# A change to a kernel

A Trainium2 kernel in raw Bass. Each change is traced through the code before it is run; then its result is given, and at the end why.

## The inputs

From the reference program:

~~~python
kernel_name = 'mk_xattn_seq_d4_seqx_r8_778f7b'
~~~

The reference program's inputs, by name, type and shape:

~~~text
x: float32 [4, 256, 256]
ctx_2048: float32 [4, 256, 256]
mask_BxS2_ik0: int32 [4, 256]
mask_Bx1xSxS2_ff0: float32 [4, 1, 256, 256]
L0_xattn_ln1_scale: float32 [256]
L0_xattn_ln1_offset: float32 [256]
L0_xattn_wq1: float32 [256, 2048]
L0_xattn_bq1: float32 [2048]
L0_xattn_wk1: float32 [256, 2048]
L0_xattn_bk1: float32 [2048]
L0_xattn_wv1: float32 [256, 2048]
L0_xattn_bv1: float32 [2048]
L0_xattn_wo1: float32 [2048, 256]
L0_xattn_bo1: float32 [256]
L0_xattn_bias_k1: float32 [1, 1, 16, 128]
L0_xattn_bias_v1: float32 [1, 1, 16, 128]
L0_xattn_ln2_scale: float32 [256]
L0_xattn_ln2_offset: float32 [256]
L0_xattn_wq2: float32 [256, 2048]
L0_xattn_bq2: float32 [2048]
L0_xattn_wk2: float32 [256, 2048]
L0_xattn_bk2: float32 [2048]
L0_xattn_wv2: float32 [256, 2048]
L0_xattn_bv2: float32 [2048]
L0_xattn_wo2: float32 [2048, 256]
L0_xattn_bo2: float32 [256]
L0_xattn_bias_k2: float32 [1, 1, 16, 128]
L0_xattn_bias_v2: float32 [1, 1, 16, 128]
L0_xattn_ln_mlp_scale: float32 [256]
L0_xattn_ln_mlp_offset: float32 [256]
L0_xattn_w_fc1: float32 [256, 1024]
L0_xattn_b_fc1: float32 [1024]
L0_xattn_w_fc2: float32 [1024, 256]
L0_xattn_b_fc2: float32 [256]
L1_xattn_q_w: float32 [256, 256]
L1_xattn_q_b: float32 [256]
L1_xattn_kv_w: float32 [256, 512]
L1_xattn_kv_b: float32 [512]
L1_xattn_out_w: float32 [256, 256]
L1_xattn_out_b: float32 [256]
L1_xattn_postnorm_w: float32 [256]
L1_xattn_mlp_w1: float32 [256, 1024]
L1_xattn_mlp_b1: float32 [1024]
L1_xattn_mlp_w2: float32 [1024, 256]
L1_xattn_mlp_b2: float32 [256]
L2_xattn_Wq: float32 [256, 256]
L2_xattn_bq: float32 [256]
L2_xattn_Wk: float32 [256, 64]
L2_xattn_bk: float32 [64]
L2_xattn_Wv: float32 [256, 64]
L2_xattn_bv: float32 [64]
L2_xattn_Wo: float32 [256, 256]
L2_xattn_bo: float32 [256]
L2_xattn_gamma: float32 [256]
L2_xattn_beta: float32 [256]
L3_xattn_q_w: float32 [256, 256]
L3_xattn_q_b: float32 [256]
L3_xattn_kv_w: float32 [256, 512]
L3_xattn_kv_b: float32 [512]
L3_xattn_out_w: float32 [256, 256]
L3_xattn_out_b: float32 [256]
L3_xattn_postnorm_w: float32 [256]
L3_xattn_mlp_w1: float32 [256, 1024]
L3_xattn_mlp_b1: float32 [1024]
L3_xattn_mlp_w2: float32 [1024, 256]
L3_xattn_mlp_b2: float32 [256]
~~~

## The kernel

This version passes the check below. Parts that the changes do not touch are left out, as marked.

~~~python
from contextlib import ExitStack
import concourse.bass as bass
from concourse import mybir
P = 128
B = 4
S = 256
D = 256
T = B * S
TT = T // P
KT = D // P
QT = S // P
H0, K0 = 16, 128
E0 = H0 * K0
F = 1024
FT = F // P
# ... lines 16 to 24 left out
def wait(eng, sem, count):
    if isinstance(count, int) and count <= 0:
        return
    eng.wait_ge(sem, count)
class Core:
    def __init__(self, nc, ctx, ins):
        self.nc, self.ctx, self.ins = nc, ctx, ins
        self.used = []
        self.x = self.sb("x_tok", [P, TT, D])
        self.xT = self.sb("xT", [P, KT, T])
        self.cT = self.sb("ctxT", [P, KT, T])
        self.c_hi, self.c_lo = None, None
        self.ident = self.sb("ident", [P, P])
        self.cols = self.sb("cols", [P, 2, P])
        self.maskrow = nc.dram_tensor("maskrow", (B, 2 * S), F32).ap()
        self.wq, self.wkv = self.sb("wq", [P, KT, D]), self.sb("wkv", [P, KT, 2 * D])
        self.bv_row = self.sb("bv_row", [P, 2 * D])
    def sb(self, name, shape, dt=F32):
        return self.ctx.enter_context(self.nc.sbuf_tensor(name, shape, dt))
# ... lines 44 to 46 left out
        ins, view = self.ins, "(t p) n -> p t n"
# ... lines 48 to 63 left out
class Stage:
    def __init__(self, core, name, holds_others):
        self.core, self.name, self.ctx, self.holds_others = core, name, ExitStack(), holds_others
        self.sems = []
# ... lines 68 to 75 left out
    def sb(self, name, shape, dt=F32):
        return self.ctx.enter_context(self.core.nc.sbuf_tensor(f"{self.name}_{name}", shape, dt))
    def psum(self, name, shape):
        return self.ctx.enter_context(self.core.nc.psum_tensor(f"{self.name}_{name}", shape, F32))
    def sem(self, name):
        self.sems.append(self.core.nc.alloc_semaphore(name=f"{self.name}_{name}"))
        return self.sems[-1]
    def slot_sems(self, name, count):
        return [self.sem(f"{name}{n}") for n in range(count)]
COLS0 = [("L0_xattn_ln1_scale", KT), ("L0_xattn_ln1_offset", KT), ("L0_xattn_bq1", H0), ("L0_xattn_bk1", H0),
# ... lines 86 to 88 left out
COLS1 = [("L0_xattn_ln2_scale", KT), ("L0_xattn_ln2_offset", KT), ("L0_xattn_bq2", H0), ("L0_xattn_bk2", H0),
         ("L0_xattn_bias_k2", H0), ("L0_xattn_bias_v2", H0), ("L3_xattn_q_b", KT), ("L3_kv_b_k", KT),
         ("L3_xattn_postnorm_w", KT), ("L3_xattn_mlp_b1", FT), ("L2_xattn_bk", 1)]
L2_BK = 64
def column_places():
    places = {}
    for n, group in enumerate((COLS0, COLS1)):
        at = 0
        for name, count in group:
            places[name] = (n, at, count)
            at += count
    return places
PLACES = column_places()
# ... lines 102 to 108 stand in the diff
        rows = st.sb("rows", [P, 2, P])
        mask_i = st.sb("mask_i", [B, S], I32)
        mask_f = st.sb("mask_f", [B, 2 * S], F32R)
        turned = st.psum("turned", [P, 4, 512])
        turned_cols = st.psum("turned_cols", [P, 2, P])
        ctx_in, rows_in, x_in = st.sem("ctx_in"), st.sem("rows_in"), st.sem("x_in")
# ... lines 115 to 148 stand in the diff
                nc.gpsimd.memset(rows[:], 0.0).then_inc(rows_zeroed, 1)
                nc.gpsimd.memset(core.ident[:], 0.0).then_inc(zeroed, 1)
# ... lines 151 to 156 stand in the diff
                pe.wait_ge(ctx_in, 32)
                for kt in range(KT):
                    for half in range(2):
# ... lines 160 to 163 left out
                        mm.then_inc(ctx_turned, 1)
                pe.wait_ge(rows_in, 16 * len(PLACES))
# ... lines 166 to 169 left out
            def _(dve):
                nc.vector.memset(mask_f[:, S:2 * S].bitcast(F32), 0.0).then_inc(masked, 1)
# ... lines 172 to 189 stand in the diff
    nc, ident = core.nc, core.ident
    with core.stage(name) as st:
        turned = st.psum("turned", [P, 4, 512])
        tile_turned = st.sem("tile_turned")
        chunks = [(kt, slice(half * 512, (half + 1) * 512)) for half in range(2) for kt in range(KT)]
# ... lines 195 to 211 left out
def norm_turn(core, name, src, ahead, norm, eps, scale, offset=None, factor=1.0):
# ... lines 213 to 215 left out
    with core.stage(name) as st:
# ... lines 217 to 221 left out
        turned = st.psum("turned", [P, 4, 512])
        stats_done, mv_done, msq_done, base_done, power_set, rstd_done, shift_done = [
            st.sem(n) for n in ("stats_done", "mv_done", "msq_done", "base_done", "power_set", "rstd_done",
                                "shift_done")]
        normed_done, sc_done, tile_turned, hi_done, flat_done = [
# ... lines 227 to 232 stand in the diff
        with nc.Block() as block:
            @block.sync
            def _(sp):
# ... lines 236 to 242 stand in the diff
                for t in range(HT):
                    if rms:
                        nc.scalar.activation(normed[:, t], src[:, t], ACT.Copy, scale=rstd[:, t:t + 1]
# ... lines 246 to 250 left out
                for n, (kt, cols) in enumerate(chunks):
                    bias = 0.0 if rms else sc[:, KT + kt:KT + kt + 1]
# ... lines 253 to 255 left out
                    nc.scalar.activation(ahead.h_hi[:, kt, cols], turned[:, n, :], ACT.Identity, bias=bias,
                                         scale=sc[:, kt:kt + 1]).then_inc(hi_done, 1)
# ... lines 258 to 263 stand in the diff
                nc.gpsimd.memset(power[:], -0.5).then_inc(power_set, 1)
                pool.wait_ge(power_set, 1)
                for half in range(2):
# ... lines 267 to 273 stand in the diff
                    tiles = range(half * HT, (half + 1) * HT)
                    for t in tiles:
# ... lines 276 to 281 left out
                    if rms:
                        nc.vector.tensor_tensor(half_of(msq, half), mean, mean, ALU.mult).then_inc(msq_done, 1)
                        dve.wait_ge(msq_done, half + 1)
                        nc.vector.scalar_tensor_tensor(out=half_of(base, half), in0=half_of(msq, half), scalar=eps,
                                                       in1=var, op0=ALU.add, op1=ALU.add).then_inc(base_done, 1)
                    else:
                        nc.vector.tensor_scalar(half_of(base, half), var, eps, None, ALU.add).then_inc(base_done, 1)
                nc.vector.tensor_scalar(sc[:, 0:KT], scale, factor, None, ALU.mult).then_inc(sc_done, 1)
                if not rms:
                    nc.vector.tensor_scalar(sc[:, KT:2 * KT], offset, factor, None, ALU.mult).then_inc(sc_done, 1)
                    dve.wait_ge(rstd_done, 1)
# ... lines 293 to 298 stand in the diff
                        nc.vector.tensor_scalar(normed[:, t, :], src[:, t, :], rstd[:, t:t + 1], None, ALU.mult
                                                ).then_inc(normed_late, 1)
# ... lines 301 to 306 stand in the diff
                    hi = ahead.h_hi[:, kt, cols].bitcast(F32)
                    if rms:
                        nc.vector.scalar_tensor_tensor(out=ahead.h_lo[:, kt, cols], in0=turned[:, n, :],
                                                       scalar=sc[:, kt:kt + 1], in1=hi, op0=ALU.mult,
# ... lines 311 to 318 left out
                if not rms:
                    for n in range(KT, 2 * KT):
                        kt, cols = chunks[n]
                        dve.wait_ge(tile_turned, n + 1)
# ... lines 323 to 332 stand in the diff
                            mm = nc.tensor.transpose(turned[:, KT * half + kt, i * P:(i + 1) * P],
                                                     normed[:, HT * half + i, kt * P:(kt + 1) * P], ident[:])
# ... lines 335 to 344 left out
NKP = NK + 1
NPAIR = H0 // 2
# ... lines 347 to 359 stand in the diff
        return [x for x in PE_STEPS[s] if x[0] == "Y" or x[0] == "G" and x[1] in self.groups(p, s)]
    def number(self, p, s, kind, n):
        before = len(self.users(p, 0)) if s else 0
        return self.ahead + self.PAIR * p + before + self.users(p, s).index((kind, n))
    def bank(self, p, s, kind, n):
        return self.users(p, s).index((kind, n)) % 2
    def of_full(self, p, s, kind, n):
        users = [x for x in PE_STEPS[s] if x[0] in "YG"]
        return self.ahead + self.PAIR * p + s * self.EVEN + users.index((kind, n))
    def qk_out(self, p, s):
# ... lines 370 to 380 stand in the diff
        self.core, self.i = core, 1
        self.h_hi, self.h_lo = st.sb("h_hi", [P, KT, T], F32R), st.sb("h_lo", [P, KT, T], F32R)
        self.wqk_raw, self.wv_raw = st.sb("wqk_raw", [P, 2, KT, K0]), st.sb("wv_raw", [P, KT, PW])
        self.wqk_hi, self.wqk_lo = [st.sb(n, [P, 2, 2, KT, K0], F32R) for n in ("wqk_hi", "wqk_lo")]
        self.wv_hi, self.wv_lo = [st.sb(n, [P, KT, PW], F32R) for n in ("wv_hi", "wv_lo")]
        self.k_hi, self.k_lo = st.sb("k_hi", [P, 2, B, NKP], F32R), st.sb("k_lo", [P, 2, B, NKP], F32R)
        self.v_hi, self.v_lo = [st.sb(n, [P, 2, TT, PW], F32R) for n in ("v_hi", "v_lo")]
        self.one = st.sb("one", [P, 1])
        self.vbias, self.bv_row = st.sb("vbias", [P, E0]), st.sb("bv_row", [P, E0])
        self.next_vbias, self.next_bv = st.sb("next_vbias", [P, PW]), st.sb("next_bv", [P, PW])
        self.bo_row = st.sb("bo_row", [P, D])
    def rows_of(self, name, i):
        flat = self.core.ins[f"L0_xattn_{name}{i}"]
# ... lines 394 to 402 stand in the diff
        if isinstance(n, int) and n * width == E0:
            return self.core.ins[f"L0_xattn_{name}{self.i + 1}"][:, 0:width]
        return self.input(name)[:, bass.ds(n * width, width)]
    def load_qk(self, sp, h, sem):
        for n, w in enumerate(("wq", "wk")):
            sp.dma_start(self.wqk_raw[:, n], self.place(w, h, K0).rearrange("(t p) n -> p t n", p=P)).then_inc(sem, 16)
    def load_v(self, sp, p, sem):
        sp.dma_start(self.wv_raw[:], self.place("wv", p, PW).rearrange("(t p) n -> p t n", p=P)).then_inc(sem, 16)
    def times_one(self, n):
        return self.one[:].broadcast_to([P, n])
    def qk_parts(self, s):
        flat = "p a t n -> p (a t n)"
        return self.wqk_raw[:].rearrange(flat), self.wqk_hi[:, s].rearrange(flat), self.wqk_lo[:, s].rearrange(flat)
# ... lines 416 to 424 stand in the diff
    def prepare_scalar(self, act, z):
        if self.i > 1:
            return
        for n, (raw, hi, _) in enumerate((self.qk_parts(0), self.v_parts())):
            act.wait_ge((z.w_in0, z.w_in1)[n], (32, 16)[n])
            self.core.nc.scalar.activation(hi, raw, ACT.Copy).then_inc(z.hi_split, 1)
    def prepare_pool(self, pool, z):
        nc = self.core.nc
        if self.i > 1:
            return
        nc.gpsimd.memset(self.one[:], 1.0)
        for n, (raw, hi, lo) in enumerate((self.qk_parts(0), self.v_parts())):
            pool.wait_ge(z.hi_split, n + 1)
            nc.gpsimd.tensor_tensor(lo, raw, hi.bitcast(F32), ALU.subtract)
def cross_attention0(core, i, w):
# ... lines 440 to 447 stand in the diff
        wo_hi, wo_lo = st.sb("wo_hi", [P, 2, D], F32R), st.sb("wo_lo", [P, 2, D], F32R)
        q_hi, q_lo = st.sb("q_hi", [P, 2, T], F32R), st.sb("q_lo", [P, 2, T], F32R)
        k_hi, k_lo, v_hi, v_lo = w.k_hi, w.k_lo, w.v_hi, w.v_lo
        v_sum = st.sb("v_sum", [P, 2, 512])
# ... lines 452 to 457 left out
        vb = st.sb("vb", [P, PW])
# ... lines 459 to 465 left out
        z = type("Semaphores", (), {n: st.sem(n) for n in sems})
        bq, bk, bkey, bv = (columns(core, name % v) for v in ("bq", "bk", "bias_k", "bias_v"))
        def pairs(eng, body):
            body(0, 0)
            with eng.Fori(0, (NPAIR - 2) // 2) as r:
                body(2 * r + 1, 1)
                body(2 * r + 2, 0)
# ... lines 473 to 487 stand in the diff
                def load_qk(h):
# ... lines 489 to 496 stand in the diff
                            load_qk(h + 2)
# ... lines 498 to 506 left out
            def _(pool):
                core.clear_used(pool)
                nc.gpsimd.memset(k_hi[:, :, :, NK:NKP].bitcast(F32), 0.0).then_inc(z.zero_set, 1)
                nc.gpsimd.memset(k_lo[:, :, :, NK:NKP].bitcast(F32), 0.0).then_inc(z.zero_set, 1)
                nc.gpsimd.tensor_copy(bk_hi[:], bkey).then_inc(z.raw_hi, 1)
                pool.wait_ge(z.raw_hi, 1)
                nc.gpsimd.tensor_tensor(bk_lo[:], bkey, bk_hi[:].bitcast(F32), ALU.subtract).then_inc(z.raw_hi, 1)
                pool.wait_ge(z.raw_hi, 2)
                def split_qk(h, s, free):
# ... lines 516 to 518 left out
                    raw, hi, lo = w.qk_parts(s)
                    nc.gpsimd.tensor_tensor(hi, raw, w.times_one(raw.shape[1]), ALU.mult).then_inc(z.wqk_split, 1)
                    pool.wait_ge(z.wqk_split, 2 * h - 1)
                    nc.gpsimd.tensor_tensor(lo, raw, hi.bitcast(F32), ALU.subtract).then_inc(z.wqk_split, 1)
                def split_v(p):
                    pool.wait_ge(z.wv_in, 16 * p)
                    wait(pool, z.turn_done, turns.v_out(p - 1))
                    raw, hi, lo = w.v_parts()
                    nc.gpsimd.tensor_tensor(hi, raw, w.times_one(raw.shape[1]), ALU.mult).then_inc(z.wv_split, 1)
                    pool.wait_ge(z.wv_split, 2 * p - 1)
                    nc.gpsimd.tensor_tensor(lo, raw, hi.bitcast(F32), ALU.subtract).then_inc(z.wv_split, 1)
                def split_o(p):
                    pool.wait_ge(z.wo_in, 16 * (p + 1))
                    if not (isinstance(p, int) and p == 0):
                        pool.wait_ge(z.turn_done, turns.of_full(p - 1, 1, "Y", B - 1) + 1)
                    raw, hi, lo = [x[:].rearrange("p h n -> p (h n)") for x in (wo_raw, wo_hi, wo_lo)]
                    nc.gpsimd.tensor_tensor(hi, raw, w.times_one(raw.shape[1]), ALU.mult).then_inc(z.wo_split, 1)
                    pool.wait_ge(z.wo_split, 2 * p + 1)
                    nc.gpsimd.tensor_tensor(lo, raw, hi.bitcast(F32), ALU.subtract).then_inc(z.wo_split, 1)
                def split_values(number, p, vs, j):
                    pool.wait_ge(z.turn_out, number + 1)
                    raw = v_sum[:, j % 2]
                    hi, lo = [x[:, vs, 2 * j:2 * j + 2].rearrange("p t d -> p (t d)") for x in (v_hi, v_lo)]
                    nc.gpsimd.tensor_tensor(hi, raw, w.times_one(512), ALU.mult).then_inc(z.v_split, 1)
                    pool.wait_ge(z.v_split, v_parts_out(p, 2 * j + 1))
                    nc.gpsimd.tensor_tensor(lo, raw, hi.bitcast(F32), ALU.subtract).then_inc(z.v_split, 1)
                def key_bias(h, s):
                    wait(pool, z.s_done, B * (h - 1))
                    for part, src in ((k_hi, bk_hi), (k_lo, bk_lo)):
                        nc.gpsimd.tensor_copy(part[:, s, :, S:NK].rearrange("p b o -> p (b o)"),
                                              src[:, bass.ds(h, 1)].bitcast(F32).broadcast_to([P, B])
# ... lines 550 to 558 stand in the diff
                    for s, h, groups, fetch in halves(p):
                        if s == 0 and fetch:
# ... lines 561 to 574 left out
            def _(act):
                def group(number, bank, h, s, g):
# ... lines 577 to 580 left out
                    if g < 2:
                        nc.scalar.activation(q_hi[:, s, g * 512:(g + 1) * 512], ps, ACT.Identity,
                                             bias=hc[:, s, 0:1]).then_inc(z.g_hi, 1)
                    else:
                        nc.scalar.activation(k_out(k_hi, s, g - 2), ps.rearrange("p (b t) -> p b t", t=S),
                                             ACT.Identity, bias=hc[:, s, 1:2]).then_inc(z.g_hi, 1)
                def step(kind, n, p, s, h):
                    u = B * h + n
                    if kind == "E":
                        act.wait_ge(z.max_done, u + 1)
                        wait(act, z.t_done, u - 1)
                        for qt in range(QT):
                            nc.scalar.activation(prob[:, n % 2, qt, 0:NK], s_ps[:, n % 2, qt, 0:NK], ACT.Exp,
                                                 bias=negmax[:, n % 2, qt:qt + 1],
# ... lines 595 to 601 left out
                    elif kind == "C":
                        act.wait_ge(z.t_done, u + 1)
                        wait(act, z.v_done, u - 1)
                        nc.scalar.activation(pT_hi[:, n % 2], t_ps[:], ACT.Copy).then_inc(z.t_hi, 1)
                    elif kind == "H":
# ... lines 607 to 613 stand in the diff
                        for kind, n in ACT_STEPS[s]:
                            if not left_out(kind, n, groups):
# ... lines 616 to 618 left out
            def _(dve):
# ... lines 620 to 631 left out
                def set_pair(p):
                    if not (isinstance(p, int) and p == 0):
                        wait(dve, z.turn_out, turns.v_out(p - 1))
                    if isinstance(p, int) and p == NPAIR:
                        dve.wait_ge(z.next_in, 32)
                        bv, bias = w.next_bv[:], w.next_vbias[:]
                    else:
                        bv, bias = (row[:, bass.ds(p * PW, PW)] for row in (w.bv_row, w.vbias))
                    nc.vector.tensor_tensor(vb[:], bv, bias, ALU.subtract).then_inc(z.pair_set, 1)
                def group(number, bank, h, s, g):
                    dve.wait_ge(z.g_hi, q_k_out(h, g))
                    ps = g_ps[:, bank]
                    if g < 2:
                        cols = slice(g * 512, (g + 1) * 512)
                        nc.vector.scalar_tensor_tensor(out=q_lo[:, s, cols], in0=ps, scalar=hc[:, s, 0:1],
                                                       in1=q_hi[:, s, cols].bitcast(F32), op0=ALU.add,
                                                       op1=ALU.subtract).then_inc(z.turn_out, 1)
                    else:
                        nc.vector.scalar_tensor_tensor(out=k_out(k_lo, s, g - 2),
                                                       in0=ps.rearrange("p (b t) -> p b t", t=S),
                                                       scalar=hc[:, s, 1:2],
# ... lines 653 to 659 stand in the diff
                                            g_ps[:, bank].rearrange("p (t d) -> p t d", d=PW),
                                            vb[:].rearrange("p (o d) -> p o d", o=1).broadcast_to([P, 2, PW]),
                        ALU.add).then_inc(z.turn_out, 1)
                def step(kind, n, p, s, h, vs):
# ... lines 664 to 685 left out
                    elif kind == "L":
                        dve.wait_ge(z.o_hi, u + 1)
                        cols = slice(n * S, (n + 1) * S)
                        nc.vector.scalar_tensor_tensor(out=oT_lo[:, s, cols], in0=o_ps[:, 0:S],
                                                       scalar=hc[:, s, 2:3],
                                                       in1=oT_hi[:, s, cols].bitcast(F32), op0=ALU.add,
                                                       op1=ALU.subtract).then_inc(z.o_lo, 1)
                    elif kind == "Y":
# ... lines 694 to 697 left out
                        xb = core.x[:, QT * n:QT * n + QT]
                        nc.vector.tensor_tensor(xb, g_ps[:, bank].rearrange("p (t d) -> p t d", d=D), xb, ALU.add
# ... lines 700 to 712 stand in the diff
                            set_head(h + 1, 1 - s)
                            dve.wait_ge(z.head_set, h + 2)
                        if s == 0 and 4 in groups:
# ... lines 716 to 721 left out
            def _(pe):
                def product(out, left, right, start=True, stop=True):
                    (a_hi, a_lo), (b_hi, b_lo) = left, right
                    nc.tensor.matmul(out, a_hi, b_hi, start=start, stop=False)
                    nc.tensor.matmul(out, a_hi, b_lo, start=False, stop=False)
                    return nc.tensor.matmul(out, a_lo, b_hi, start=False, stop=stop)
# ... lines 728 to 730 left out
                def group(number, bank, h, s, g):
# ... lines 732 to 734 left out
                    n, cols = g // 2, slice(g % 2 * 512, (g % 2 + 1) * 512)
# ... lines 736 to 740 left out
                def values(number, bank, p, j):
                    take_turn(number)
                    wait(pe, z.wv_split, 2 * p)
                    for tj in range(2):
                        tok = slice((2 * j + tj) * P, (2 * j + tj + 1) * P)
                        for kt in range(KT):
                            mm = product(g_ps[:, bank, tj * PW:(tj + 1) * PW], (c_hi[:, kt, tok], c_lo[:, kt, tok]),
                                         (w.wv_hi[:, kt], w.wv_lo[:, kt]), kt == 0, kt == KT - 1)
                    mm.then_inc(z.turn_done, 1)
                def step(kind, n, p, s, h, vs):
# ... lines 751 to 753 left out
                    if kind == "S":
                        if n == 0:
                            pe.wait_ge(z.turn_out, turns.qk_out(p, s))
# ... lines 757 to 767 left out
                    elif kind == "T":
# ... lines 769 to 771 left out
                        for kt in range(QT):
                            for qt in range(QT):
                                at = (kt * QT + qt) * P
# ... lines 775 to 777 left out
                    elif kind == "V":
# ... lines 779 to 782 left out
                        for kt in range(QT):
                            left = [x[:, vs, QT * n + kt, s * K0:(s + 1) * K0] for x in (v_hi, v_lo)]
                            right = [x[:, n % 2, kt * S:(kt + 1) * S] for x in (pT_hi, pT_lo)]
                            mm = product(o_ps[:, 0:S], left, right, kt == 0, kt == QT - 1)
                        mm.then_inc(z.v_done, 1)
                    elif kind == "Y":
# ... lines 789 to 791 left out
                        for qt in range(QT):
                            cols = slice(n * S + qt * P, n * S + (qt + 1) * P)
                            for a in range(2):
                                mm = product(g_ps[:, bank, qt * D:(qt + 1) * D], (oT_hi[:, a, cols], oT_lo[:, a, cols]),
# ... lines 796 to 813 stand in the diff
        self.w1_raw = st.sb("w1_raw", [P, 2, KT, F // 2])
        self.w1_hi, self.w1_lo = [st.sb(n, [P, 2, KT, F // 2], F32R) for n in ("w1_hi", "w1_lo")]
    def prepare_sync(self, sp, z):
        for half in range(2):
            src = self.core.ins[self.w1][:, half * (F // 2):(half + 1) * (F // 2)].rearrange("(t p) f -> p t f", p=P)
            sp.dma_start(self.w1_raw[:, half], src).then_inc((z.w_in0, z.w_in1)[half], 16)
    def prepare_scalar(self, act, z):
        for half in range(2):
            act.wait_ge((z.w_in0, z.w_in1)[half], 16)
            self.core.nc.scalar.activation(self.w1_hi[:, half], self.w1_raw[:, half], ACT.Copy).then_inc(z.hi_split, 1)
    def prepare_pool(self, pool, z):
        for half in range(2):
            pool.wait_ge(z.hi_split, half + 1)
            self.core.nc.gpsimd.tensor_tensor(self.w1_lo[:, half], self.w1_raw[:, half],
                                              self.w1_hi[:, half].bitcast(F32), ALU.subtract)
def mlp(core, name, w, b1, w2, b2, gelu, next_layer=None, out=None):
    nc, ins = core.nc, core.ins
    with core.stage(name) as st:
# ... lines 832 to 839 left out
        next_in = st.sem("next_in")
# ... lines 841 to 866 left out
                def product(out, left, right, start, stop):
                    (a_hi, a_lo), (b_hi, b_lo) = left, right
                    nc.tensor.matmul(out, a_hi, b_hi, start=start, stop=False)
                    nc.tensor.matmul(out, a_hi, b_lo, start=False, stop=False)
                    return nc.tensor.matmul(out, a_lo, b_hi, start=False, stop=stop)
# ... lines 872 to 925 left out
def norm_and_mlp(core, layer, src, w1, b1, w2, b2, gelu, next_layer=None, out=None, **norm):
# ... lines 927 to 932 left out
    def __init__(self, layer):
        self.layer, self.grouped = layer, layer == 2
        self.HD = 8 if self.grouped else 16
        self.NQ = 8 if self.grouped else 4
        self.quads = B * self.NQ
        self.kheads = 1 if self.grouped else 4
        self.NK = S if self.grouped else 2 * S
        self.NKT = self.NK // P
        self.W = 4 * self.HD
        self.VW = self.kheads * self.HD
        self.scale = self.HD ** -0.5 if self.grouped else 1.0 / self.HD
        self.MASK_ROW, self.MAX_ROW = 3 * self.HD, P - 1
def load_stacks(core, c, sp, q_stack, k_stack, q_st, k_st, i, s, q_in, k_in):
    HD = c.HD
# ... lines 947 to 957 left out
def small_projections(core, c, q_stack, k_stack, v_all, q_st, k_st, v_st, mask):
    nc, ins, L = core.nc, core.ins, c.layer
    with core.stage(f"p{L}") as st:
# ... lines 961 to 964 left out
        KM = 1 if c.grouped else KT
        KP = 64 if c.grouped else P
        q_f, q_hi, q_lo = (st.sb("q_f", [P, KT, T]), st.sb("q_hi", [P, KT, T], F32R), st.sb("q_lo", [P, KT, T], F32R))
        k_f = st.sb("k_f", [KP, KM, B, n_k, S])
        k_hi, k_lo = st.sb("k_hi", [KP, KM, B, n_k, S], F32R), st.sb("k_lo", [KP, KM, B, n_k, S], F32R)
        qk_ps, v_ps = st.psum("qk_ps", [P, 4, 512]), st.psum("v_ps", [P, 4, 512])
        mask_in, qk_done, qk_f, qk_hi, qk_lo, v_done, v_out, stored = [
            st.sem(n) for n in ("mask_in", "qk_done", "qk_f", "qk_hi", "qk_lo", "v_done", "v_out",
                                "stored")]
        ones_set, stacks_zero, v_zero, rows_in, first_in = [
            st.sem(n) for n in ("ones_set", "stacks_zero", "v_zero", "rows_in", "first_in")]
# ... lines 976 to 986 left out
        groups = [(True, m, src, half) for m in range(KM) for src in range(n_k) for half in range(2)]
# ... lines 988 to 1100 left out
def wide_projections(core, c, q_stack, k_stack, q_st, k_st, v_st, mask):
    nc, ins, L = core.nc, core.ins, c.layer
    with core.stage(f"p{L}") as st:
        KW = 64
        wq, wkv, bv_row = core.wq, core.wkv, core.bv_row
        KP = KW
        q_f, q_hi, q_lo = (st.sb("q_f", [P, KT, T]), st.sb("q_hi", [P, KT, T], F32R), st.sb("q_lo", [P, KT, T], F32R))
        k_f = st.sb("k_f", [KP, T])
        k_hi, k_lo = st.sb("k_hi", [KP, T], F32R), st.sb("k_lo", [KP, T], F32R)
        qk_ps, v_ps = st.psum("qk_ps", [P, 4, 512]), st.psum("v_ps", [P, 4, 512])
        mask_in, qk_done, qk_f, qk_hi, qk_lo, v_done, v_out = [
            st.sem(n) for n in ("mask_in", "qk_done", "qk_f", "qk_hi", "qk_lo", "v_done", "v_out")]
# ... lines 1113 to 1118 left out
        groups = [(True, 0, half) for half in range(2)] + [(False, m, half) for m in range(KT) for half in range(2)]
# ... lines 1120 to 1207 left out
def wide_attention(core, c, q_stack, k_stack, o_all, q_st, k_st, v_st, mask):
    nc, L = core.nc, c.layer
    HD, NQ, NKT, NH = c.HD, c.NQ, c.NKT, 4
# ... lines 1211 to 1230 left out
        z = type("Semaphores", (), {n: st.sem(n) for n in names})
# ... lines 1232 to 1318 left out
                def values(i, kt):
                    if kt == 0:
                        pe.wait_ge(z.exp_done, NH * (i + 1))
                        wait(pe, z.x_out, i)
                    for h in range(NH):
                        mm = nc.tensor.matmul(ox_ps[32 * h:32 * h + 32, 0], v_st[:, i, kt], probT[:, i % 2, h, kt],
                                              start=(kt == 0), stop=(kt == NKT - 1))
                    if kt == NKT - 1:
                        mm.then_inc(z.o_done, 1)
# ... lines 1328 to 1345 left out
def small_attention(core, c, q_stack, k_stack, v_all, o_all, q_st, k_st, v_st, mask):
    nc, L = core.nc, c.layer
    HD, NKT, KH = c.HD, c.NKT, c.kheads
# ... lines 1349 to 1385 left out
        z = type("Semaphores", (), {n: st.sem(n) for n in names})
# ... lines 1387 to 1546 left out
                def values(kt, i, s):
                    if kt == 0:
                        pe.wait_ge(z.exp_done, NE * (i - 2))
                        pe.wait_ge(z.v_in, i - 2)
                        wait(pe, z.o_out, i - 3)
                    for j in range(4):
                        mm = nc.tensor.matmul(o_ps[32 * j:32 * j + 32, 0:S], v_st[:, s, kt, j % KH],
                                              prob_of(s, j, kt), start=(kt == 0), stop=(kt == NKT - 1))
                    if kt == NKT - 1:
                        mm.then_inc(z.o_done, 1)
# ... lines 1557 to 1580 left out
    nc, ins = core.nc, core.ins
# ... lines 1582 to 1584 left out
        w_in, b_in, turned, t_out, x_ready, y_done, y_out = [
            st.sem(n) for n in ("w_in", "b_in", "turned", "t_out", "x_ready", "y_done", "y_out")]
# ... lines 1587 to 1629 left out
    nc, ins = core.nc, core.ins
# ... lines 1631 to 1634 left out
        rows_in, stats_done, mv_done, base_done, power_set, rstd_done, x_norm, x_scaled = [
            st.sem(n) for n in ("rows_in", "stats_done", "mv_done", "base_done", "power_set", "rstd_done", "x_norm",
                                "x_scaled")]
        next_in = st.sem("next_in")
# ... lines 1639 to 1672 left out
def small_layer(core, layer, wo, bo, out=None):
# ... lines 1674 to 1682 left out
    with core.stage(f"a{layer}", holds_others=True) as outer:
# ... lines 1684 to 1702 left out
        else:
            name = f"L{layer}_xattn_%s"
            norm_and_mlp(core, layer, a_tok, name % "mlp_w1", name % "mlp_b1", name % "mlp_w2", name % "mlp_b2",
                         ACT.Gelu_apprx_tanh, 2 if layer == 1 else None, out, norm="rms", eps=EPS,
                         scale=columns(core, name % "postnorm_w"))
def program(nc, ins, out):
    with ExitStack() as ctx:
# ... lines 1710 to 1718 stand in the diff
                              columns(core, f"L0_xattn_ln{i}_offset"), float(K0) ** -0.5)
                    cross_attention0(core, i, ahead)
# ... lines 1721 to 1726 left out
def kernel(**inputs):
# ... lines 1728 to 1731 left out
    arrays, ins = {}, {}
    for name, value in inputs.items():
        a = np.ascontiguousarray(value)
        arrays[name] = a
        ins[name] = nc.dram_tensor(name, a.shape, mybir.dt.from_np(a.dtype), kind="ExternalInput").ap()
# ... lines 1737 to 1740 left out
~~~

## The check

Each version is built for the chip and then run in the instruction-level simulator with its race detector on. The run must end, and the outputs must be finite and agree with the reference within bounds. A version can fail by a data race, a semaphore race, a deadlock, NaN or inf, wrong values, a read of memory that it has not written, or a refusal by the build. The simulator fills memory that was never written with NaN and refuses most reads of bytes that still belong to an earlier tile.

## Change 1, to the kernel above

~~~diff
--- before.py
+++ after.py
@@ -102,7 +102,7 @@
 def columns(core, name):
     n, at, count = PLACES[name]
     return core.cols[:, n, at:at + count]
-def setup(core):
+def setup(core, ahead):
     nc, ins = core.nc, core.ins
     with core.stage("setup") as st:
         c_tok = st.sb("c_tok", [P, TT, D])
@@ -115,34 +115,47 @@
         zeroed, ident_made, rows_zeroed = st.sem("zeroed"), st.sem("ident_made"), st.sem("rows_zeroed")
         cols_turned, ctx_turned, masked, mask_out = (
             st.sem("cols_turned"), st.sem("ctx_turned"), st.sem("masked"), st.sem("mask_out"))
-        ctx_out, ctx_hi = st.sem("ctx_out"), st.sem("ctx_hi")
+        ctx_hi = st.sem("ctx_hi")
+        z = type("Semaphores", (), {n: st.sem(n) for n in ("w_in0", "w_in1", "hi_split", "vrows_in")})
+        groups = [list(PLACES.items())[n * len(COLS0):][:(len(COLS0), len(COLS1))[n]] for n in range(2)]
+        def load_columns(eng, n):
+            for name, (_, at, count) in groups[n]:
+                if name.endswith("kv_b_k"):
+                    src = ins[name[:2] + "_xattn_kv_b"].rearrange("(c p two) -> c p two", p=P, two=2)[:, :, 0]
+                    eng.dma_start(rows[at:at + count, n, :], src, allow_slow_non_contiguous=True).then_inc(rows_in, 16)
+                elif name == "L2_xattn_bk":
+                    src = ins[name].rearrange("(c p) -> c p", c=1)
+                    eng.dma_start(rows[at:at + 1, n, 0:L2_BK], src).then_inc(rows_in, 16)
+                else:
+                    flat = ins[name]
+                    if len(flat.shape) == 4:
+                        flat = flat.rearrange("a b h k -> (a b h k)")
+                    eng.dma_start(rows[at:at + count, n, :], flat.rearrange("(c p) -> c p", p=P)).then_inc(rows_in, 16)
+        chunks = [(kt, slice(half * 512, (half + 1) * 512)) for kt in range(KT) for half in range(2)]
         with nc.Block() as block:
             @block.sync
             def _(sp):
                 sp.dma_start(c_tok[:], ins["ctx_2048"].rearrange("b (t p) d -> p (b t) d", p=P)).then_inc(ctx_in, 16)
                 sp.dma_start(mask_i[:], ins["mask_BxS2_ik0"]).then_inc(ctx_in, 16)
                 sp.dma_start(core.x[:], ins["x"].rearrange("b (t p) d -> p (b t) d", p=P)).then_inc(x_in, 16)
+                ahead.load_qk(sp, 0, z.w_in0)
+                ahead.load_v(sp, 0, z.w_in1)
+                sp.wait_ge(rows_zeroed, 1)
+                load_columns(sp, 1)
+                ahead.load_first_rows(sp, 1, z.vrows_in)
                 sp.wait_ge(masked, 2)
                 sp.dma_start(core.maskrow, mask_f[:].bitcast(F32)).then_inc(mask_out, 16)
                 sp.wait_ge(mask_out, 16)
                 sp.wait_ge(x_in, 16)
+                sp.wait_ge(z.vrows_in, 32)
             @block.scalar
             def _(act):
                 act.wait_ge(rows_zeroed, 1)
-                for name, (n, at, count) in PLACES.items():
-                    if name.endswith("kv_b_k"):
-                        src = ins[name[:2] + "_xattn_kv_b"].rearrange("(c p two) -> c p two", p=P, two=2)[:, :, 0]
-                        act.dma_start(rows[at:at + count, n, :], src, allow_slow_non_contiguous=True
-                                      ).then_inc(rows_in, 16)
-                    elif name == "L2_xattn_bk":
-                        src = ins[name].rearrange("(c p) -> c p", c=1)
-                        act.dma_start(rows[at:at + 1, n, 0:L2_BK], src).then_inc(rows_in, 16)
-                    else:
-                        flat = ins[name]
-                        if len(flat.shape) == 4:
-                            flat = flat.rearrange("a b h k -> (a b h k)")
-                        act.dma_start(rows[at:at + count, n, :], flat.rearrange("(c p) -> c p", p=P)
-                                      ).then_inc(rows_in, 16)
+                load_columns(act, 0)
+                for n, (kt, cols) in enumerate(chunks):
+                    act.wait_ge(ctx_turned, n + 1)
+                    nc.scalar.activation(core.c_hi[:, kt, cols], turned[:, n, :], ACT.Copy).then_inc(ctx_hi, 1)
+                ahead.prepare_scalar(act, z)
             @block.gpsimd
             def _(pool):
                 core.clear_used(pool)
@@ -151,6 +164,7 @@
                 pool.wait_ge(zeroed, 1)
                 nc.gpsimd.affine_select(out=core.ident[:], in_=core.ident[:], compare_op=ALU.not_equal, fill=1.0,
                                         base=0, pattern=[[-1, P]], channel_multiplier=1).then_inc(ident_made, 1)
+                ahead.prepare_pool(pool, z)
             @block.tensor
             def _(pe):
                 pe.wait_ge(ident_made, 1)
@@ -172,18 +186,11 @@
                 dve.wait_ge(ctx_in, 32)
                 nc.vector.tensor_scalar(mask_f[:, 0:S], mask_i[:], 0.0, MASKED, ALU.is_equal, ALU.mult
                                         ).then_inc(masked, 1)
-                for kt in range(KT):
-                    for half in range(2):
-                        dve.wait_ge(ctx_turned, 2 * kt + half + 1)
-                        nc.vector.tensor_copy(core.cT[:, kt, half * 512:(half + 1) * 512],
-                                              turned[:, 2 * kt + half, :]).then_inc(ctx_out, 1)
-                dve.wait_ge(ctx_out, 2 * KT)
-                for kt in range(KT):
-                    nc.vector.tensor_copy(core.c_hi[:, kt], core.cT[:, kt]).then_inc(ctx_hi, 1)
-                for kt in range(KT):
-                    dve.wait_ge(ctx_hi, kt + 1)
-                    nc.vector.tensor_tensor(core.c_lo[:, kt], core.cT[:, kt], core.c_hi[:, kt].bitcast(F32),
+                for n, (kt, cols) in enumerate(chunks):
+                    dve.wait_ge(ctx_hi, n + 1)
+                    nc.vector.tensor_tensor(core.c_lo[:, kt, cols], turned[:, n, :], core.c_hi[:, kt, cols].bitcast(F32),
                                             ALU.subtract)
+                    nc.vector.tensor_copy(core.cT[:, kt, cols], turned[:, n, :])
                 dve.wait_ge(cols_turned, 1)
                 nc.vector.tensor_copy(core.cols[:], turned_cols[:])
 def turn(core, name, src):
@@ -227,6 +234,7 @@
             st.sem(n) for n in ("normed_done", "sc_done", "tile_turned", "hi_done", "flat_done")]
         normed_late, flat_late = st.sem("normed_late"), st.sem("flat_late")
         z = type("Semaphores", (), {n: st.sem(n) for n in ("w_in0", "w_in1", "rows_in", "hi_split")})
+        front = FrontParts(st, core, ahead) if ahead.has_front() else None
         chunks = [(kt, slice(half * 512, (half + 1) * 512)) for half in range(2) for kt in range(KT)]
         def half_of(t, half):
             return t[:, half * HT:(half + 1) * HT]
@@ -236,7 +244,11 @@
                 ahead.prepare_sync(sp, z)
             @block.scalar
             def _(act):
-                ahead.prepare_scalar(act, z)
+                if front:
+                    for g in range(2):
+                        front.keys_high(act, g)
+                else:
+                    ahead.prepare_scalar(act, z)
                 act.wait_ge(rstd_done, 1)
                 if not rms:
                     act.wait_ge(shift_done, 1)
@@ -258,6 +270,8 @@
                     if not rms and n < KT:
                         nc.scalar.activation(core.xT[:, kt, cols], turned[:, n, :], ACT.Identity, bias=bias,
                                              scale=sc[:, kt:kt + 1]).then_inc(flat_done, 1)
+                    if front:
+                        front.values_high(act, n)
             @block.gpsimd
             def _(pool):
                 core.clear_used(pool)
@@ -267,7 +281,11 @@
                     pool.wait_ge(base_done, half + 1)
                     nc.gpsimd.tensor_tensor(out=half_of(rstd, half), in0=half_of(base, half), in1=half_of(power, half),
                                             op=ALU.pow).then_inc(rstd_done, 1)
-                ahead.prepare_pool(pool, z)
+                if front:
+                    for j in range(4):
+                        front.values_low(pool, j)
+                else:
+                    ahead.prepare_pool(pool, z)
             @block.vector
             def _(dve):
                 for half in range(2):
@@ -293,6 +311,10 @@
                     nc.vector.scalar_tensor_tensor(out=half_of(shift, 0), in0=mv[:, 0:HT, 0], scalar=-1.0,
                                                    in1=half_of(rstd, 0), op0=ALU.mult, op1=ALU.mult
                                                    ).then_inc(shift_done, 1)
+                if front:
+                    front.bias(dve)
+                    for g in range(2):
+                        front.keys_low(dve, g)
                 dve.wait_ge(rstd_done, 2)
                 for t in range(HT, TT):
                     if rms:
@@ -301,6 +323,9 @@
                     else:
                         nc.vector.tensor_scalar(normed[:, t, :], src[:, t, :], mv[:, t, 0:1], rstd[:, t:t + 1],
                                                 ALU.subtract, ALU.mult).then_inc(normed_late, 1)
+                if front:
+                    for j in range(2):
+                        front.values_sum(dve, j)
                 def lower(n):
                     kt, cols = chunks[n]
                     dve.wait_ge(hi_done, n + 1)
@@ -323,10 +348,18 @@
                         nc.vector.tensor_scalar(core.xT[:, kt, cols], turned[:, n, :], sc[:, kt:kt + 1],
                                                 sc[:, KT + kt:KT + kt + 1], ALU.mult, ALU.add).then_inc(flat_late, 1)
                 for n in range(len(chunks)):
+                    if front and n in (1, 2):
+                        front.values_sum(dve, n + 1)
                     lower(n)
             @block.tensor
             def _(pe):
+                if front:
+                    for g in range(2):
+                        front.keys(pe, g)
                 for half in range(2):
+                    if front:
+                        for j in (2 * half, 2 * half + 1):
+                            front.values(pe, j)
                     pe.wait_ge((normed_done, normed_late)[half], HT)
                     for kt in range(KT):
                         for i in range(HT):
@@ -347,13 +380,12 @@
 PW = 2 * K0
 class Turns:
     PAIR, EVEN = 16, 6
-    def __init__(self, first):
-        self.ahead = 8 if first else 2
-        self.first = first
+    def __init__(self, follows):
+        self.ahead, self.follows = 2, follows
     def groups(self, p, s):
         if not (isinstance(p, int) and p == NPAIR - 1):
             return range(6)
-        if self.first:
+        if self.follows:
             return range(2, 6) if s else range(6)
         return range(0) if s else range(4)
     def users(self, p, s):
@@ -370,11 +402,11 @@
         if s:
             return self.number(p, 0, "G", 3) + 1
         if isinstance(p, int) and p == 0:
-            return 4 if self.first else 2
+            return 2
         return self.of_full(p - 1, 1, "G", 3) + 1
     def v_out(self, p):
         if isinstance(p, int) and p == 0:
-            return 8 if self.first else 0
+            return 0
         return self.of_full(p - 1, 1, "G", 5) + 1
 class CrossBuffers:
     def __init__(self, st, core):
@@ -394,9 +426,11 @@
         if len(flat.shape) == 4:
             flat = flat.rearrange("a b h k -> (a b h k)")
         return flat.rearrange("(o n) -> o n", o=1)
-    def load_next_rows(self, sp, sem):
+    def load_first_rows(self, sp, i, sem):
         for row, src in ((self.next_vbias, "bias_v"), (self.next_bv, "bv")):
-            sp.dma_start(row[:], self.rows_of(src, self.i + 1)[:, 0:PW].broadcast_to([P, PW])).then_inc(sem, 16)
+            sp.dma_start(row[:], self.rows_of(src, i)[:, 0:PW].broadcast_to([P, PW])).then_inc(sem, 16)
+    def has_front(self):
+        return self.i == 1
     def input(self, name):
         return self.core.ins[f"L0_xattn_{name}{self.i}"]
     def place(self, name, n, width):
@@ -416,9 +450,6 @@
     def v_parts(self):
         return [w[:].rearrange("p t n -> p (t n)") for w in (self.wv_raw, self.wv_hi, self.wv_lo)]
     def prepare_sync(self, sp, z):
-        if self.i == 1:
-            self.load_qk(sp, 0, z.w_in0)
-            self.load_v(sp, 0, z.w_in1)
         for row, src in ((self.vbias, "bias_v"), (self.bv_row, "bv"), (self.bo_row, "bo")):
             sp.dma_start(row[:], self.rows_of(src, self.i).broadcast_to(list(row.shape))).then_inc(z.rows_in, 16)
         sp.wait_ge(z.rows_in, 48)
@@ -440,8 +471,8 @@
     nc, ins = core.nc, core.ins
     name = f"L0_xattn_%s{i}"
     wo = ins[name % "wo"]
-    first = i == 1
-    turns = Turns(first)
+    follows = i == 1
+    turns = Turns(follows)
     with core.stage(f"a{i}") as st:
         h_hi, h_lo, c_hi, c_lo = w.h_hi, w.h_lo, core.c_hi, core.c_lo
         wo_raw = st.sb("wo_raw", [P, 2, D])
@@ -473,15 +504,15 @@
             body(NPAIR - 1, 1)
         def halves(p):
             last = isinstance(p, int) and p == NPAIR - 1
-            return [(0, 2 * p, turns.groups(p, 0), not last or first), (1, 2 * p + 1, turns.groups(p, 1), not last)]
+            return [(0, 2 * p, turns.groups(p, 0), not last or follows), (1, 2 * p + 1, turns.groups(p, 1), not last)]
         def left_out(kind, n, groups):
             return kind == "G" and n not in groups
         def q_k_out(h, g):
             if isinstance(h, int) and h in (0, H0):
-                return 4 * h + g + 1 if h == 0 else 4 * h + g - 1
-            return 4 * h + g + 1 if first else 4 * h + g - 1
+                return g + 1 if h == 0 else 4 * h + g - 3
+            return 4 * h + g - 1
         def v_parts_out(p, n):
-            return 8 * p + n if first else 8 * (p - 1) + n
+            return 8 * (p - 1) + n
         with nc.Block() as block:
             @block.sync
             def _(sp):
@@ -489,8 +520,8 @@
                     wait(sp, z.wqk_split, 2 * (h - 1))
                     w.load_qk(sp, h, z.wqk_in)
                 load_qk(1)
-                if first:
-                    w.load_next_rows(sp, z.next_in)
+                if follows:
+                    w.load_first_rows(sp, i + 1, z.next_in)
                 def body(p, vs):
                     for s, h, _, fetch in halves(p):
                         if fetch:
@@ -550,9 +581,6 @@
                                               ).then_inc(z.kbias, 1)
                 key_bias(0, 0)
                 split_qk(1, 1, None)
-                if first:
-                    for j in range(4):
-                        split_values(4 + j, 0, 0, j)
                 nc.gpsimd.tensor_tensor(core.x[:], core.x[:], w.bo_row[:].rearrange("p (o n) -> p o n", o=1)
                                         .broadcast_to([P, TT, D]), ALU.add).then_inc(z.bo_added, 1)
                 def body(p, vs):
@@ -607,7 +635,7 @@
                         act.wait_ge(z.v_done, u + 1)
                         nc.scalar.activation(oT_hi[:, s, n * S:(n + 1) * S], o_ps[:, 0:S], ACT.Identity,
                                              bias=hc[:, s, 2:3]).then_inc(z.o_hi, 1)
-                for g in range(4 if first else 2):
+                for g in range(2):
                     group(g, g % 2, 0, 0, g)
                 def body(p, vs):
                     for s, h, groups, _ in halves(p):
@@ -653,7 +681,7 @@
                                                        in1=k_out(k_hi, s, g - 2).bitcast(F32), op0=ALU.add,
                                                        op1=ALU.subtract).then_inc(z.turn_out, 1)
                 def values(number, bank, p, vs, j):
-                    dve.wait_ge(z.pair_set, p + 1 if first else p)
+                    dve.wait_ge(z.pair_set, p)
                     dve.wait_ge(z.turn_done, number + 1)
                     wait(dve, z.v_split, v_parts_out(p, 2 * j - 2))
                     nc.vector.tensor_tensor(v_sum[:, j % 2].rearrange("p (t d) -> p t d", d=PW),
@@ -700,13 +728,8 @@
                                                 ).then_inc(z.turn_out, 1)
                 set_head(0, 0)
                 dve.wait_ge(z.head_set, 1)
-                if first:
-                    set_pair(0)
-                for g in range(4 if first else 2):
+                for g in range(2):
                     group(g, g % 2, 0, 0, g)
-                if first:
-                    for j in range(4):
-                        values(4 + j, j % 2, 0, 0, j)
                 def body(p, vs):
                     for s, h, groups, _ in halves(p):
                         if len(groups):
@@ -796,18 +819,75 @@
                                              (wo_hi[:, a], wo_lo[:, a]), a == 0, a == 1)
                         mm.then_inc(z.turn_done, 1)
                 pe.wait_ge(z.zero_set, 2)
-                for g in range(4 if first else 2):
+                for g in range(2):
                     group(g, g % 2, 0, 0, g)
-                if first:
-                    for j in range(4):
-                        values(4 + j, j % 2, 0, j)
                 def body(p, vs):
                     for s, h, groups, _ in halves(p):
                         for kind, n in PE_STEPS[s]:
                             if not left_out(kind, n, groups):
                                 step(kind, n, p, s, h, vs)
                 pairs(pe, body)
+class FrontParts:
+    def __init__(self, st, core, w):
+        self.core, self.nc, self.w = core, core.nc, w
+        self.vb, self.v_sum = st.sb("vb", [P, PW]), st.sb("v_sum", [P, 4, 512])
+        self.k_ps, self.v_ps = st.psum("k_ps", [P, 2, 512]), st.psum("v_ps", [P, 2, 512])
+        names = ("k_done", "k_hi_done", "vb_set", "v_done", "v_summed", "v_hi_done")
+        self.z = type("Semaphores", (), {n: st.sem(n) for n in names})
+        self.bias_k = columns(core, "L0_xattn_bk1")[:, 0:1]
+    def product(self, out, left, right, start, stop):
+        (a_hi, a_lo), (b_hi, b_lo) = left, right
+        self.nc.tensor.matmul(out, a_hi, b_hi, start=start, stop=False)
+        self.nc.tensor.matmul(out, a_hi, b_lo, start=False, stop=False)
+        return self.nc.tensor.matmul(out, a_lo, b_hi, start=False, stop=stop)
+    def keys(self, pe, g):
+        w, core, cols = self.w, self.core, slice(g * 512, (g + 1) * 512)
+        for kt in range(KT):
+            mm = self.product(self.k_ps[:, g], (w.wqk_hi[:, 0, 1, kt], w.wqk_lo[:, 0, 1, kt]),
+                              (core.c_hi[:, kt, cols], core.c_lo[:, kt, cols]), kt == 0, kt == KT - 1)
+        mm.then_inc(self.z.k_done, 1)
+    def keys_high(self, act, g):
+        act.wait_ge(self.z.k_done, g + 1)
+        self.nc.scalar.activation(self.w.k_hi[:, 0, 2 * g:2 * g + 2, 0:S],
+                                  self.k_ps[:, g].rearrange("p (b t) -> p b t", t=S), ACT.Identity, bias=self.bias_k
+                                  ).then_inc(self.z.k_hi_done, 1)
+    def keys_low(self, dve, g):
+        dve.wait_ge(self.z.k_hi_done, g + 1)
+        at = slice(2 * g, 2 * g + 2)
+        self.nc.vector.scalar_tensor_tensor(out=self.w.k_lo[:, 0, at, 0:S],
+                                            in0=self.k_ps[:, g].rearrange("p (b t) -> p b t", t=S), scalar=self.bias_k,
+                                            in1=self.w.k_hi[:, 0, at, 0:S].bitcast(F32), op0=ALU.add, op1=ALU.subtract)
+    def bias(self, dve):
+        self.nc.vector.tensor_tensor(self.vb[:], self.w.next_bv[:], self.w.next_vbias[:], ALU.subtract
+                                     ).then_inc(self.z.vb_set, 1)
+    def values(self, pe, j):
+        w, core = self.w, self.core
+        wait(pe, self.z.v_summed, j - 1)
+        for tj in range(2):
+            tok = slice((2 * j + tj) * P, (2 * j + tj + 1) * P)
+            for kt in range(KT):
+                mm = self.product(self.v_ps[:, j % 2, tj * PW:(tj + 1) * PW],
+                                  (core.c_hi[:, kt, tok], core.c_lo[:, kt, tok]), (w.wv_hi[:, kt], w.wv_lo[:, kt]),
+                                  kt == 0, kt == KT - 1)
+        mm.then_inc(self.z.v_done, 1)
+    def values_sum(self, dve, j):
+        dve.wait_ge(self.z.vb_set, 1)
+        dve.wait_ge(self.z.v_done, j + 1)
+        self.nc.vector.tensor_tensor(self.v_sum[:, j].rearrange("p (t d) -> p t d", d=PW),
+                                     self.v_ps[:, j % 2].rearrange("p (t d) -> p t d", d=PW),
+                                     self.vb[:].rearrange("p (o d) -> p o d", o=1).broadcast_to([P, 2, PW]), ALU.add
+                                     ).then_inc(self.z.v_summed, 1)
+    def values_high(self, act, j):
+        act.wait_ge(self.z.v_summed, j + 1)
+        self.nc.scalar.activation(self.w.v_hi[:, 0, 2 * j:2 * j + 2].rearrange("p t d -> p (t d)"), self.v_sum[:, j],
+                                  ACT.Copy).then_inc(self.z.v_hi_done, 1)
+    def values_low(self, pool, j):
+        pool.wait_ge(self.z.v_hi_done, j + 1)
+        hi, lo = [x[:, 0, 2 * j:2 * j + 2].rearrange("p t d -> p (t d)") for x in (self.w.v_hi, self.w.v_lo)]
+        self.nc.gpsimd.tensor_tensor(lo, self.v_sum[:, j], hi.bitcast(F32), ALU.subtract)
 class MlpBuffers:
+    def has_front(self):
+        return False
     def __init__(self, st, core, w1):
         self.core, self.w1 = core, w1
         self.h_hi, self.h_lo = st.sb("h_hi", [P, KT, T], F32R), st.sb("h_lo", [P, KT, T], F32R)
@@ -1710,9 +1790,9 @@
         core = Core(nc, ctx, ins)
         with core.stage("c", holds_others=True) as held:
             core.c_hi, core.c_lo = held.sb("c_hi", [P, KT, T], F32R), held.sb("c_lo", [P, KT, T], F32R)
-            setup(core)
             with core.stage("x", holds_others=True) as st:
                 ahead = CrossBuffers(st, core)
+                setup(core, ahead)
                 for i in (1, 2):
                     ahead.i = i
                     norm_turn(core, f"n0{i}", core.x, ahead, "ln", LN_EPS0, columns(core, f"L0_xattn_ln{i}_scale"),
~~~

### Trace

1. The hunks, in order.
 - `setup(core, ahead)`: new signature. `ctx_out` goes. New semaphores `w_in0`, `w_in1`, `hi_split`, `vrows_in`. Column loads are split between sync and scalar. The `c_hi` copy moves to ScalarE, and `c_lo` and `cT` are taken from PSUM `turned`. The weight preparation is called here.
 - `norm_turn`: a `FrontParts` object (`vb`, `v_sum`, `k_ps`, `v_ps`, six semaphores) is woven into five engines.
 - `Turns`: `ahead` is 2 always; `qk_out` and `v_out` start from 2 and 0.
 - `CrossBuffers`: `load_first_rows`, `has_front`; `prepare_sync` loses the weight loads.
 - `cross_attention0`: counts `q_k_out`, `v_parts_out` and `pair_set` change; the initial key and value groups go.
 - `MlpBuffers.has_front`, and `program` calls `setup` after `CrossBuffers`.

2. Column loads. `list(PLACES.items())[n * len(COLS0):][:(len(COLS0), len(COLS1))[n]]` gives entries 0..len(COLS0)-1 for n=0 and the rest for n=1. The dictionary keeps insertion order, so `rows[..., n, :]` gets group n. Each engine waits `rows_zeroed` first. Can two queues raising one semaphore fool PE? It waits for `16 * len(PLACES)`, the full total of all DMAs, so only complete arrival meets it. Closed.

3. Context parts. `chunks` is (0,h0),(0,h1),(1,h0),(1,h1), so n = 2*kt+half, the index `turned` had before. ScalarE waits `ctx_turned >= n+1` and reads bank n; DVE waits `ctx_hi >= n+1` before reading bank n. For n=0, DVE reads bank 0 while ScalarE may read bank 1. The Trainium skill's PSUM page says that any two of the three engines collide in one bank and quadrant, but the banks differ here. PE writes each bank once, before its increment. The subtraction has one PSUM input and one SBUF input, which VectorE allows. `c_hi` is in SBUF and complete by `ctx_hi`.

4. Weights in `setup`. `ahead.i` is 1 from the constructor, so `place` takes head 0 of layer 1. `load_qk` raises `w_in0` twice (32) and `load_v` raises `w_in1` once (16); `prepare_scalar` waits exactly 32 and 16. It writes `wqk_hi[:, 0]` and `wv_hi`. Pool waits `hi_split` 1 and 2 before the low parts. `one` is set there too, before attention uses it. `vrows_in` collects two DMAs and sync waits for 32. Could ScalarE block PE? Its column DMAs are issued before its `ctx_turned` waits, PE's context transposes need only `ctx_in` and `ident_made`, and sync issues its columns before waiting on `masked`. No cycle.

5. Space. The norm stage holds `turned` (4 banks), `k_ps` (2) and `v_ps` (2): 8 banks, the whole of PSUM, which fits unless a left-out line takes another. SBUF gains 1 KiB for `vb` and 8 KiB for `v_sum`. The attention stage holds the same outer buffers plus `q_hi`, `q_lo` (16 KiB), an `oT` pair of like size and more, so the norm and setup peaks are not the largest.

6. Front keys. `wqk_hi[:, 0, 1, kt]` is slot 0, weight 1 (`wk`), matching `for n, w in enumerate(("wq", "wk"))`. `c` columns g*512 give two batches of 256, which is `k_hi[:, 0, 2g:2g+2, 0:S]`. Start falls at kt 0 and stop at kt 1, and each g has its own bank. ScalarE waits `k_done`, DVE waits `k_hi_done`; PE does not write `k_ps` again. `bias_k` is in `core.cols`, written at the end of setup.

7. Front values. `values(j)` uses bank j%2 and waits `v_summed >= j-1`: j=0,1 no wait, j=2 waits 1, j=3 waits 2. That is exactly the DVE read of the former occupant. Within a bank, tj=0 finishes before tj=1 starts; clearing bits of the bank leaves finished data alone. `vb` is awaited through `vb_set`. `v_sum` has four slots, so no reuse. Each j writes token tiles 2j and 2j+1: `v_hi[:, 0, 0:2]` through `[:, 0, 6:8]`. Pool reads `v_sum` and `v_hi` in SBUF after `v_hi_done`.

8. Does the weave deadlock? PE: keys, values 0 and 1, half-0 transposes, values 2 and 3, half-1 transposes. DVE: `keys_low`, late normalisation, sums 0 and 1, then the waits `tile_turned` 3 and 4. PE gets there after `v_summed` 2, already produced. In the last loop, sum 2 precedes `lower(1)` and sum 3 precedes `lower(2)`. ScalarE at n=2 raises `hi_done` to 3 before waiting `v_summed` 3; sum 2 needs only `v_done` 3. At n=3 it waits for 4, after `hi_done` 4. Before that, `keys_high` waits only on PE work from setup's data. All orders close; the half-1 waits on `flat_late` in left-out lines are fed by DVE before its last loop.

9. Turn numbers. Pair 0 now starts at number 2: six users in s=0 (2..7), ten in s=1 (8..17), next pair 18 = 2+16. `qk_out(0,0)` is 2: q groups 0 and 1. `qk_out(0,1)` is 2+3+1=6 if G3 is the fourth user in `PE_STEPS[0]`. For the last pair `follows` keeps `range(6)` and `range(2,6)`; indices alternate banks, and 2+16*7 and the six even users keep the parity.

10. `q_k_out`: head 0 gives 1, 2. Head 1, g=0 gives 3; middle head 8, g=0 gives 31 = 2+4*7+1. By head 15 the count is 2+60=62, and head 16, g=2 gives 64+2-3=63. Correct.

11. Values: pair 1 has `v_parts_out(1, n)=n`, and no earlier `v_split` exists now. Pair 8 has 56+n after seven pairs of eight. `pair_set`: `set_pair(1)` makes 1 and `values` waits 1; `set_pair(8)` is the eighth and `values` waits 8. Pair 0's values occupy slot 0, which `vs=0` reads.

12. Does reloading `next_bv` in attention 1 disturb `FrontParts.bias`? That read sits in the earlier block, finished before the new stage. `load_first_rows(sp, i + 1, z.next_in)` fetches layer 2, and `set_pair(NPAIR)` waits 32.

13. For i=2, `has_front` is false and `prepare_scalar` and `prepare_pool` return, so layer 2's carried K, V and weights survive. `MlpBuffers` answers false. No printed line still uses `first`, `ctx_out` or `load_next_rows`.

14. Weighing: no fault was found. The riskiest new access is PE's `values(2)` overwriting `v_ps` bank 0, closed by `wait(pe, self.z.v_summed, j - 1)`. The remaining doubt lies in left-out lines. The forecast is a pass.

Verdict before the run: it passes the check (chance of passing: 85 in 100).

### Result

The version passed the check. It also gave the right result on a Trainium2 chip.

## Why change 1 passed

A near version deadlocked:

~~~text
DeadlockException: Deadlock detected!
simulate(): machine quiescent with 12 timeline(s) still parked — deadlock:
  Core 0: DVE waits for ACT, ACT waits for DVE.
  The program has branches, so an instruction said to be still to come may never run.
  Core 0: DVE is stuck at I-2129 (TensorScalarPtr, kernel.py:676): a1_g_hi (Sem149) is 63 and must be >= 65. ACT I-1406 (Activation, kernel.py:611) would add 1, but comes 9 instructions after I-1392, where ACT is stuck.
[cut]
~~~

From that version to this one:

~~~diff
--- before.py
+++ after.py
@@ -509,5 +509,7 @@
             return kind == "G" and n not in groups
         def q_k_out(h, g):
-            return g + 1 if isinstance(h, int) and h == 0 else 4 * h + g - 1
+            if isinstance(h, int) and h in (0, H0):
+                return g + 1 if h == 0 else 4 * h + g - 3
+            return 4 * h + g - 1
         def v_parts_out(p, n):
             return 8 * (p - 1) + n
~~~

The fragile place is the count in `q_k_out` for `H0`, the next layer's first head. `g_hi` rises once per query or key group on ScalarE, and DVE waits `dve.wait_ge(z.g_hi, q_k_out(h, g))`.

With the head 0 keys moved into `FrontParts`, `for g in range(2)` gives 2 increments for head 0. Heads 1 to 15 give 4 each, 60 in all, so the count is 62. In the last half `range(2, 6)` leaves out the query groups 0 and 1, so `H0` adds only g=2 and g=3, reaching 63 and 64. `4 * h + g - 3` yields exactly those: 64+2-3=63 and 64+3-3=64.

The near version used `4 * h + g - 1` there, which gives 65 and 66, beyond the total of 64. Its message matches: DVE sees `a1_g_hi` at 63 and needs 65. I-1406, likely the g=3 activation, would only make 64, and ACT itself is stuck waiting for DVE. In the old kernel 65 was right, since head 0 gave four increments there.

The rule comes from the code: for a wait to cover the awaited group, its value must be at least the number of increments made up to that group, and it must be a count that can be reached without the waiter's own later work.

The trace in hindsight. The forecast was right. Step 10 decided it: head 1 g=0 gives 3, head 8 g=0 gives 31, heads 0 to 15 total 62, and head 16 g=2 gives 63, the very value the near version missed by 2. Recounted, step 1 has a false detail: it says `FrontParts` is woven into five engines, but the diff calls `front` only in the scalar, gpsimd, vector and tensor blocks, and the sync block of `norm_turn` is unchanged. Nothing in the forecast rests on it. Step 9's "2+3+1=6" rests on the order in `PE_STEPS`, which is left out, and step 5's eight PSUM banks and its SBUF peak rest on left-out allocations. The pass settles that the allocations fit in PSUM and SBUF, and the chip run gave the right result. Step 14 named the `v_ps` reuse as riskiest; what happens without that wait is not run.

To carry over. When groups move out of a stage whose semaphore waits are closed-form counts, recount each branch of the formula, the special last head included, against the increments that remain.
